# A change to a kernel

A Trainium2 kernel in raw Bass. Each change is traced through the code before it is run; then its result is given, and at the end why.

## The inputs

From the reference program:

~~~python
kernel_name = 'mk_adaln_d1_jaxref_r8_bd6605'
_drawn_inputs = setup_inputs
def setup_inputs(seed: int=0):
    np.random.seed(seed)
    _w = jnp.asarray
    def _L0_attn_setup():
        import jax, jax.numpy as jnp
        import numpy as np
        B, S, HID = (2, 256, 512)
        H, P, N, G, K = (128, 64, 128, 8, 4)
        INTER = H * P
        CONV_DIM = INTER + 2 * G * N
        CHUNK = 128
        EPS = 1e-05
        DT_MIN, DT_MAX = (0.0, 100.0)
        def _segsum(a):
            c = a.shape[-1]
            s = jnp.cumsum(a, axis=-1)
            diff = s[..., :, None] - s[..., None, :]
            mask = jnp.tril(jnp.ones((c, c), dtype=bool))
            return jnp.where(mask, diff, -jnp.inf)
        key = jax.random.key(seed)
        ks = jax.random.split(key, 4)
        proj = INTER + CONV_DIM + H
        return {'x': jax.random.normal(ks[0], (B, S, HID), jnp.float32), 'in_proj_w': jax.random.normal(ks[1], (proj, HID), jnp.float32) * 0.02, 'conv_w': jax.random.normal(ks[2], (CONV_DIM, 1, K), jnp.float32) * 0.2, 'conv_b': jnp.zeros((CONV_DIM,), jnp.float32), 'dt_bias': jnp.ones((H,), jnp.float32), 'A_log': jnp.log(jnp.arange(1, H + 1, dtype=jnp.float32)), 'D': jnp.ones((H,), jnp.float32), 'norm_w': jnp.ones((INTER,), jnp.float32), 'out_proj_w': jax.random.normal(ks[3], (HID, INTER), jnp.float32) * 0.02}
    _L0_attn_in = _L0_attn_setup()
    def _L0_ffn_setup():
        import jax, jax.numpy as jnp
        import numpy as np
        key = jax.random.key(seed)
        k1, k2, k3 = jax.random.split(key, 3)
        d_in, d_out = (512, 512)
        x = jax.random.normal(k1, (8, 128, d_in), dtype=jnp.float32)
        weight = jax.random.normal(k2, (d_out, d_in), dtype=jnp.float32) * (1.0 / np.sqrt(d_in))
        bias = jax.random.uniform(k3, (d_out,), dtype=jnp.float32, minval=-1.0 / np.sqrt(d_in), maxval=1.0 / np.sqrt(d_in))
        return {'x': x, 'weight': weight, 'bias': bias}
    _L0_ffn_in = _L0_ffn_setup()
    _L0_c = _w((lambda *s: np.random.randn(*s).astype(np.float32) * 0.05)(1, 512))
    _L0_wmod = _w((lambda *s: np.random.randn(*s).astype(np.float32) * 0.05)(512, 6 * 512) * 512 ** (-0.5))
    _d = {'L0_attn_x': _L0_attn_in['x'], 'L0_attn_in_proj_w': _L0_attn_in['in_proj_w'], 'L0_attn_conv_w': _L0_attn_in['conv_w'], 'L0_attn_conv_b': _L0_attn_in['conv_b'], 'L0_attn_dt_bias': _L0_attn_in['dt_bias'], 'L0_attn_A_log': _L0_attn_in['A_log'], 'L0_attn_D': _L0_attn_in['D'], 'L0_attn_norm_w': _L0_attn_in['norm_w'], 'L0_attn_out_proj_w': _L0_attn_in['out_proj_w'], 'L0_ffn_weight': _L0_ffn_in['weight'], 'L0_ffn_bias': _L0_ffn_in['bias'], 'L0_c': _L0_c, 'L0_wmod': _L0_wmod}
    _x0 = _d['L0_attn_x']
    _d['L0_attn_x'] = jax.random.normal(jax.random.fold_in(jax.random.key(seed), 1), (1, 1024, 512), dtype=_x0.dtype)
    del _x0
    return _d
def setup_inputs(seed=0):
    import zlib
    import numpy as np
    out = dict(_drawn_inputs(seed))
    spreads = {'L0_attn_conv_b': (0.0, 0.1),
     'L0_attn_dt_bias': (1.0, 0.6),
     'L0_attn_D': (1.0, 0.2),
     'L0_attn_norm_w': (1.0, 0.2)}
    factors = {'L0_attn_A_log': 8.0, 'L0_ffn_bias': 8.0}
    for name, (base, spread) in spreads.items():
        noise = np.random.default_rng([zlib.crc32(name.encode()), seed]).standard_normal(out[name].shape)
        drawn = base * np.exp(spread * noise) if base else spread * noise
        out[name] = jnp.asarray(drawn.astype(out[name].dtype))
    for name, factor in factors.items():
        out[name] = (out[name] * factor).astype(out[name].dtype)
    return out
~~~

## The kernel

This version passes the check below. Parts that the changes do not touch are left out, as marked.

~~~python
from contextlib import ExitStack
import concourse.bass as bass
from concourse import mybir
TOK, HID = 1024, 512
HEADS, HDIM, STATE = 128, 64, 128
GROUPS, TAPS, CHUNK = 8, 4, 128
INTER = HEADS * HDIM
NK = HID // 128
BLOCK = 512
NBLK = INTER // BLOCK
NCT = BLOCK // 128
BH = BLOCK // HDIM
HALF = 512
NZ = HALF // CHUNK
NT = TOK // 128
EPS = 1e-5
UPG = 4
FILLS0, FILLS = 11, 26
SROWS = 16
def adaln_mamba_ffn(nc: bass.Bass, x, w_in, w_out, blk_par, bc_par, dt_bias, a_log, c_col, w_mod,
                    w_ffn, b_ffn, ident_in, keep_in, rows_in, cols_in, sel_in, out):
    F, R, BF = mybir.dt.float32, mybir.dt.float32r, mybir.dt.bfloat16
    ALU, ACT = mybir.AluOpType, mybir.ActivationFunctionType
    ctx = ExitStack()
    with ctx:
        def sb(name, shape, dt=F):
            return ctx.enter_context(nc.sbuf_tensor(name, shape, dt))
        def sem(name):
            return ctx.enter_context(nc.semaphore(name))
        h_hi, h_lo = sb("h_hi", [128, NK, TOK], R), sb("h_lo", [128, NK, TOK], R)
        wx_hi, wx_lo = sb("wx_hi", [128, NCT, HID], R), sb("wx_lo", [128, NCT, HID], R)
        wg_hi, wg_lo = sb("wg_hi", [128, NCT, HID], R), sb("wg_lo", [128, NCT, HID], R)
        wo_hi, wo_lo = sb("wo_hi", [128, NCT, HID], R), sb("wo_lo", [128, NCT, HID], R)
        raw_w = sb("raw_w", [128, 2, HID])
        xc = sb("xc", [128, NCT, HALF])
        gate = sb("gate", [128, NCT, HALF])
        xdt = sb("xdt", [128, NZ, BLOCK])
        xw = sb("xw", [128, 2, BLOCK])
        prev = sb("prev", [128, NZ + 1, BLOCK])
        lm = sb("lm", [128, 4, HALF])
        ea = sb("ea", [128, 2, HALF])
        yt = sb("yt", [128, 2, HALF])
        sq = sb("sq", [128, HALF])
        ssq = sb("ssq", [128, HALF])
        g_hi, g_lo = sb("g_hi", [128, NCT, HALF], R), sb("g_lo", [128, NCT, HALF], R)
        acc = sb("acc", [128, NT, HID])
        bt = sb("bt", [128, TOK])
        craw = sb("craw", [128, TOK])
        ct = sb("ct", [128, TOK])
        cbm = sb("cbm", [128, TOK])
        part = sb("part", [128, 2, HID])
# ... lines 52 to 54 left out
        ident = sb("ident", [128, 128])
# ... lines 56 to 64 left out
        modc = sb("modc", [128, 6 * NK])
        small = sb("small", [128, 64])
        warm = sb("warm", [128, 1])
        mhalf = sb("mhalf", [128, NT])
        bn = sb("bn", [128, NT, 6])
        mv = sb("mv", [128, NT, 2])
        rs = sb("rs", [128, NT])
        bank = [ctx.enter_context(nc.psum_tensor(f"bank{i}", [128, 512], F)) for i in range(8)]
        def scratch(name, shape, dt=F):
            return nc.dram_tensor(name, shape, dt, kind="Internal").ap()
        rows_d = scratch("rows_d", (NBLK, 4, 8, TOK))
        neg_d = scratch("neg_d", (2, NBLK, 4, 2, NZ, 2, CHUNK))
        dtw_d = scratch("dtw_d", (NBLK, 128, 2, 2, NZ * BH))
        dec_d = scratch("dec_d", (2, NBLK, BH, NZ))
        part_d = scratch("part_d", (NT, 128, HID))
        d_x = [sem(f"d_x{i}") for i in range(NT)]
        d_const, d_raw = sem("d_const"), sem("d_raw")
        d_mod = [sem(f"d_mod{i}") for i in range(6)]
        d_scr = sem("d_scr")
        t_mod, t_dt, t_dtt = sem("t_mod"), sem("t_dt"), sem("t_dtt")
# ... lines 85 to 91 stand in the diff
                                                    sem("v_row"), sem("v_x1"))
        t_ffn, v_y, v_done, d_out = sem("t_ffn"), sem("v_y"), sem("v_done"), sem("d_out")
        d_w = [sem("d_w0"), sem("d_w1")]
        d_par = [sem("d_par0"), sem("d_par1")]
        d_bpar, d_bcpar = sem("d_bpar"), sem("d_bcpar")
        d_pout = [sem("d_pout0"), sem("d_pout1")]
        d_pin = [sem("d_pin0"), sem("d_pin1")]
        t_gate, t_x, t_bc = sem("t_gate"), sem("t_x"), sem("t_bc")
        t_xt, t_out, t_st, t_ss = sem("t_xt"), sem("t_out"), sem("t_st"), sem("t_ss")
        t_btr, t_cb = sem("t_btr"), sem("t_cb")
        t_diff, t_ea, t_yo, t_yd = sem("t_diff"), sem("t_ea"), sem("t_yo"), sem("t_yd")
        a_w, a_gate, a_tap, a_bctap = sem("a_w"), sem("a_gate"), sem("a_tap"), sem("a_bctap")
        a_silu, a_bcsilu, a_l = sem("a_silu"), sem("a_bcsilu"), sem("a_l")
        a_fall, a_ea, a_hi, a_sq = sem("a_fall"), sem("a_ea"), sem("a_hi"), sem("a_sq")
        v_conv, v_bcconv, v_tap, v_bclink = sem("v_conv"), sem("v_bcconv"), sem("v_taps"), sem("v_bctaps")
        v_xdt, v_xw, v_prev = sem("v_xdt"), sem("v_xw"), sem("v_prev")
        v_acc, v_accin, v_ss, v_var = sem("v_acc"), sem("v_accin"), sem("v_ss"), sem("v_gvar")
        v_cbm, v_bl, v_m, v_t1, v_t2, v_lo = (sem("v_cbm"), sem("v_bl"), sem("v_m"), sem("v_t1"), sem("v_t2"),
                                              sem("v_lo"))
        p_w, p_dec, p_t3, p_g, p_ss, p_rstd = (sem("p_w"), sem("p_dec"), sem("p_t3"), sem("p_g"), sem("p_ss"),
                                               sem("p_rstd"))
        UNITS = UPG * GROUPS
        def ge(eng, s, value):
            if not (isinstance(value, int) and value <= 0):
                eng.wait_ge(s, value)
        def toks(hf, z=0, n=NZ):
            return slice(hf * HALF + z * CHUNK, hf * HALF + (z + n) * CHUNK)
        def chunk(z):
            return slice(z * CHUNK, (z + 1) * CHUNK)
# ... lines 121 to 134 left out
        def flat(t, a, b):
            return t[:, a:b, :].rearrange("p a n -> p (a n)")
# ... lines 137 to 140 left out
        BC_TAPS = (0, 2, 7, 9)
        W_SLOTS = {"x": (wx_hi, wx_lo), "g": (wg_hi, wg_lo), "o": (wo_hi, wo_lo)}
# ... lines 143 to 146 left out
        PRO_FILLS = ([("o", 0, DT0), ("g", 0, B0), ("g", 1, C0)] + [("x", j, X0 + j) for j in range(NCT)]
                     + [("g", j, j) for j in range(NCT)])
        assert len(PRO_FILLS) == FILLS0
        def fills(g, c, phase, last):
            u, nb, hf = UPG * g + c, 2 * g + c // 2, c % 2
            if hf == 0:
                if phase == 0:
                    return []
                k0 = 0 if c == 0 else 12
# ... lines 156 to 158 left out
            if phase == 0:
                k0 = 4 if c == 1 else 18
# ... lines 161 to 164 left out
            k0 = 8 if c == 1 else 22
# ... lines 166 to 181 left out
        PRO_ITEMS = [("bc", m) for m in range(4)] + [("x", j) for j in range(NCT)]
        def gate_bank(c, z):
            return ((7, 0, 0, 1) if c == 0 else (1, 7, 1, 0))[z]
        def item_bank(i):
            return (0, 1, 7)[i % 3]
# ... lines 187 to 192 left out
        def _(sp):
            def fill(src, k, g):
                n = FILLS0 + FILLS * g + k
                s = (FILLS0 + k) % 2
                ge(sp, p_w, n - 1)
                sp.dma_start(raw_w[:, s, :], src).then_inc(d_w[s], 16)
            def w_src(kind, tile):
                return row(w_out if kind == "o" else w_in, tile)
            def unit_params(nb, hf):
                p = hf
                rsrc = row(rows_d, nb)
                for q in range(4):
                    sp.dma_start(rt[p][32 * q:32 * q + 4, :].bitcast(F), rsrc[q, 0:4, toks(hf)]).then_inc(d_par[p], 16)
                    sp.dma_start(rt[p][32 * q + 12:32 * q + 16, :].bitcast(F), rsrc[q, 4:8, toks(hf)]).then_inc(d_par[p], 16)
                nsrc = row(neg_d[hf], nb)
                for q in range(4):
                    sp.dma_start(lh[p][32 * q + 4:32 * q + 12, :].bitcast(F),
                                 nsrc[q].rearrange("m z i s -> (m z) (i s)")).then_inc(d_par[p], 16)
                wsrc = row(dtw_d, nb)
                sp.dma_start(dtw[:, p, :, :].rearrange("p w n -> p (w n)"),
                             wsrc[:, hf, :, :].rearrange("t w n -> t (w n)")).then_inc(d_par[p], 16)
                dsrc = row(dec_d[hf].rearrange("b h z -> b (h z)"), nb)
                sp.dma_start(dec[:, p, :], dsrc.partition_broadcast(128)).then_inc(d_par[p], 16)
            for dst, src in ((small[:, 0:NK], c_col), (ident[:, :], ident_in), (keep[:, :], keep_in),
# ... lines 217 to 258 stand in the diff
            ge(sp, v_dtt, 4)
            sp.dma_start(dtw_d.rearrange("b t f w n -> t b (f w n)"),
                         flat(xdt, 0, 4).rearrange("t (b n) -> t b n", b=NBLK)).then_inc(d_scr, 16)
# ... lines 262 to 269 stand in the diff
                    todo = fills(g, c, 0, last) + fills(g, c, 1, last)
                    def load_weights(some):
                        for kind, _, tile, k, _, _ in some:
                            fill(w_src(kind, tile), k, g)
                    load_weights(todo[:2])
                    if not (last and c == 3):
                        ge(sp, p_g, 4 * u)
                        unit_params(nb if hf == 0 else nb + 1, 1 - hf)
                    if hf == 0 and not (last and c == 2):
                        ge(sp, v_lo, 4 * u)
                        sp.dma_start(bpar[:, (c // 2 + 1) % 2, :], row(blk_par, nb + 1)).then_inc(d_bpar, 16)
                    if c == 1 and not last:
                        ge(sp, v_bcconv, 4 * (g + 1))
# ... lines 283 to 292 left out
            sp.dma_start(flat(xdt, 0, 4), w_ffn).then_inc(d_fin, 16)
            sp.dma_start(gate[:, 0, :], b_ffn.broadcast_to((128, HID))).then_inc(d_fin, 16)
            for t in range(NT):
                sp.dma_start((xc if t < 4 else prev)[:, t % 4, :], xt[t, :, :]).then_inc(d_xr[t], 16)
            ov = out.rearrange("(t p) n -> t p n", p=128)
            for t in range(NT):
                sp.wait_ge(v_done, t + 1)
                sp.dma_start(ov[t, :, :], acc[:, t, :]).then_inc(d_out, 16)
            sp.wait_ge(d_out, 16 * NT)
# ... lines 302 to 304 left out
        def _(te):
            def split_product(out_ap, whi, wlo, hhi, hlo, n=NK):
                for k in range(n):
                    nc.tensor.matmul(out_ap, whi(k), hhi(k), start=(k == 0), stop=False)
                    nc.tensor.matmul(out_ap, whi(k), hlo(k), start=False, stop=False)
                    last = nc.tensor.matmul(out_ap, wlo(k), hhi(k), start=False, stop=(k == n - 1))
                return last
            def in_proj(b, slots, j, hf):
                hi, lo = slots
                return split_product(bank[b][:, :], lambda k: hi[:, j, k * 128:(k + 1) * 128],
                                     lambda k: lo[:, j, k * 128:(k + 1) * 128],
                                     lambda k: h_hi[:, k, toks(hf)], lambda k: h_lo[:, k, toks(hf)])
            def build_h(s, tile):
                for i in range(2 * NK):
# ... lines 319 to 339 stand in the diff
            def project(item, b, hf):
                kind, j = item
                if kind == "bc":
                    in_proj(b, W_SLOTS["g"], j // 2, j % 2).then_inc(t_bc, 1)
                else:
                    in_proj(b, W_SLOTS["x"], j, hf).then_inc(t_x, 1)
            def item_done(item, nb, hf, gg):
                kind, j = item
                if kind == "bc":
                    return v_bcconv, 4 * gg + j + 1
                return v_conv, 4 * (2 * nb + hf) + j + 1
            te.wait_ge(a_c, 1)
            mod_columns((0, 1), 7)
            te.wait_ge(d_const, 16 * 5)
            build_h(ln_sems[0], lambda t: acc[:, t, :])
            te.wait_ge(p_w, 1)
# ... lines 356 to 363 stand in the diff
                else:
                    te.wait_ge(p_w, 4 + item[1])
                if i >= 3:
                    te.wait_ge(*item_done(PRO_ITEMS[i - 3], 0, 0, 0))
# ... lines 368 to 383 stand in the diff
                    te.wait_ge(a_ea, 4 * (u + 1))
                    te.wait_ge(v_t1, 4 * (u + 1))
                if z == 1:
                    te.wait_ge(v_t2, 4 * (u + 1))
                if z >= 2:
                    te.wait_ge(v_acc, 4 * u + z - 1)
                split_product(bank[4 + z % 2][:, :], lambda k: g_hi[:, k, chunk(z)], lambda k: g_lo[:, k, chunk(z)],
                              lambda k: wo_hi[:, k, :], lambda k: wo_lo[:, k, :], NCT).then_inc(t_out, 1)
            def sum_squares(u):
                te.wait_ge(p_ss, 3 * (u + 1))
                for z in range(NZ):
                    last = nc.tensor.matmul(bank[6][:, z:z + 1], ssq[:, chunk(z)], ones[:, 0:1],
                                            start=True, stop=True)
                last.then_inc(t_ss, 1)
# ... lines 398 to 406 left out
            def unit(g, c, last, first):
# ... lines 408 to 433 left out
                def exp_a(j):
                    if j == 0:
                        ge(te, v_acc, 4 * (u - 1) + 3)
# ... lines 437 to 440 left out
                def group_bc():
                    te.wait_ge(a_bcsilu, 2 * g + 2)
                    ge(te, a_fall, 8 * u)
                    if first:
                        te.wait_ge(v_dtt, 2)
                    for h2 in range(2):
                        for zz in range(NZ):
# ... lines 448 to 453 stand in the diff
                        for zz in range(NZ):
                            lst = nc.tensor.transpose(bank[6 + h2][:, chunk(zz)], bt[:, toks(h2, zz, 1)], ident[:, :])
                        lst.then_inc(t_btr, 1)
                def transposes(z):
                    if z == 0:
# ... lines 459 to 466 left out
                    for j in range(NCT):
                        lst = nc.tensor.transpose(bank[2 + z % 2][:, j * 128:(j + 1) * 128], xc[:, j, chunk(z)],
                                                  ident[:, :])
                    lst.then_inc(t_xt, 1)
# ... lines 471 to 513 left out
                for j in range(NCT):
# ... lines 515 to 525 left out
                    for z in range(1 - hf, NZ):
                        lst = nc.tensor.matmul(bank[6][:, chunk(z)], prev[:, slot(hf, z), j * 128:(j + 1) * 128],
# ... lines 528 to 534 left out
                    for z in range(NZ):
                        for i in range(2):
                            h = 2 * j + i
                            lst = nc.tensor.matmul(bank[5][64 * i:64 * i + 64, chunk(z)],
# ... lines 539 to 558 left out
            for v in range(2):
                te.wait_ge(a_gate if v == 0 else a_gate, 4 * UNITS)
                for k in range(NK):
                    te.wait_ge(v_diag, NK * v + k + 1)
                    lst = nc.tensor.matmul(bank[v][:, k * 128:(k + 1) * 128], ones[:, :], lm[:, v, k * 128:(k + 1) * 128],
# ... lines 564 to 569 left out
            for t in range(NT):
                te.wait_ge(ln_sems[1]["v_hlo"], NK * (t // NZ + 1))
# ... lines 572 to 575 left out
                for k in range(NK):
                    for hi in range(2):
                        lst = nc.tensor.matmul(bank[4 + t % 2][:, :], (h_hi, h_lo)[hi][:, k, t * 128:(t + 1) * 128],
# ... lines 579 to 582 left out
        def _(se):
            act = nc.scalar.activation
            def split_fill(kind, j, n, s, nth):
                se.wait_ge(d_w[s], 16 * nth)
                act(W_SLOTS[kind][0][:, j, :], raw_w[:, s, :], ACT.Copy).then_inc(a_w, 1)
            def unit_fill(f, g):
                kind, j, _, k, s, value = f
                ge(se, s, value)
                split_fill(kind, j, None, (FILLS0 + k) % 2, (FILLS0 + k) // 2 + 1 + FILLS // 2 * g)
            def tap(item, b, nb, hf, gg, parity):
                kind, j = item
                if kind == "bc":
                    se.wait_ge(t_bc, 4 * gg + j + 1)
                    m, h2 = j // 2, j % 2
                    if j == 0:
                        se.wait_ge(d_bcpar, 16 * (gg + 1))
                        ge(se, t_st, 14 * gg)
                    if h2 == 0:
                        act(bctail[:, m, :], bank[b][:, HALF - 3:HALF], ACT.Copy)
                    act((bt, craw)[m][:, toks(h2)], bank[b][:, :], ACT.Identity, bias=bcp(m, CONV_B),
                        scale=bcp(m, TAPS - 1)).then_inc(a_bctap, 1)
                    return
                v = 2 * nb + hf
                se.wait_ge(t_x, 4 * v + j + 1)
                if j == 0 and hf == 0:
                    se.wait_ge(d_bpar, 16 * (nb + 1))
                ge(se, v_t2, 4 * (v - 1) + j + 1)
                if hf == 0:
# ... lines 611 to 631 stand in the diff
            se.wait_ge(a_dt, 2)
# ... lines 633 to 662 stand in the diff
                s = z % 2
                if z >= 2:
                    se.wait_ge(v_acc, 4 * (u - 1) + z - 1)
                else:
                    se.wait_ge(v_acc, 4 * (u - 1))
                se.wait_ge(d_pout[s], 16 * 4 * (g1 + 1))
                se.dma_start(part[:, s, :], part_d[NZ * h1 + z]).then_inc(d_pin[s], 16)
            def store_part(u, h1, z):
                se.wait_ge(v_acc, 4 * (u - 1) + z + 1)
                se.dma_start(part_d[NZ * h1 + z], part[:, z % 2, :]).then_inc(d_pout[z % 2], 16)
            def silu_x(u, j):
                se.wait_ge(v_conv, 4 * u + j + 1)
                act(xc[:, j, :], xc[:, j, :], ACT.Silu).then_inc(a_silu, 1)
            def silu_b(g):
                se.wait_ge(v_bcconv, 4 * (g + 1))
                act(bt[:, :], bt[:, :], ACT.Silu).then_inc(a_bcsilu, 1)
            def silu_c(g):
                ge(se, t_yo, 4 * UPG * g)
                act(ct[:, :], craw[:, :], ACT.Silu).then_inc(a_bcsilu, 1)
            def silu_gate(u, c, z):
                se.wait_ge(t_gate, 4 * u + z + 1)
                ge(se, p_g, 4 * (u - 1) + z + 1)
                act(gate[:, z, :], bank[gate_bank(c, z)][:, :], ACT.Silu).then_inc(a_gate, 1)
# ... lines 686 to 776 left out
            def group(g, last, first):
                for c in range(UPG):
                    unit(g, c, last, first and c == 0)
# ... lines 780 to 782 left out
            group(GROUPS - 1, True, False)
            u = UNITS
            load_part(u, GROUPS - 1, 1, 0)
            load_part(u, GROUPS - 1, 1, 1)
            load_part(u, GROUPS - 1, 1, 2)
            load_part(u, GROUPS - 1, 1, 3)
# ... lines 789 to 795 stand in the diff
            tt, stt, ts = vec.tensor_tensor, vec.scalar_tensor_tensor, vec.tensor_scalar
            def normalise(s, tile, dst, ready):
                for t in range(NT):
                    ready(t)
                    vec.bn_stats(bn[:, t, :], tile(t)).then_inc(s["v_bn"], 1)
                    ve.wait_ge(s["v_bn"], t + 1)
                    vec.bn_aggr(mv[:, t, :], bn[:, t, :]).then_inc(s["v_mv"], 1)
                ve.wait_ge(s["v_mv"], NT)
                ts(rs[:, :], mv[:, :, 1], EPS, None, ALU.add).then_inc(s["v_var"], 1)
                ve.wait_ge(s["p_rs"], 1)
# ... lines 806 to 825 stand in the diff
                    m, h2 = j // 2, j % 2
                    dst, tl, w = (bt, craw)[m][:, toks(h2)], bctail[:, m, :], lambda k: bcp(m, k)
                    ve.wait_ge(a_bctap, 4 * gg + j + 1)
                    done, link, n0 = v_bcconv, v_bclink, 14 * gg + BC_TAPS[j]
                else:
                    v, h2 = 2 * nb + hf, hf
                    dst, tl, w = xc[:, j, :], tail[:, j, :], lambda k: par(parity, j, k)
                    ve.wait_ge(a_tap, 4 * v + j + 1)
                    done, link, n0 = v_conv, v_tap, taps_before(nb, hf, j)
                ps = bank[b]
                steps = [(slice(3 - k, HALF), ps[:, 0:HALF - 3 + k], k) for k in (2, 1, 0)]
                if h2:
                    steps += [(slice(0, 3 - k), tl[:, k:3], k) for k in (2, 1, 0)]
                for r, (at, src, k) in enumerate(steps):
                    if r:
                        ve.wait_ge(link, n0 + r)
                    stt(dst[:, at], src, w(k), dst[:, at], ALU.mult, ALU.add)\
                        .then_inc(done if r == len(steps) - 1 else link, 1)
            normalise(ln_sems[0], lambda t: acc[:, t, :], lambda t: acc[:, t, :],
                      lambda t: ve.wait_ge(d_x[t], 16))
# ... lines 846 to 853 stand in the diff
                step[0] += 1
                ins.then_inc(v_dtc, 1)
                ve.wait_ge(v_dtc, step[0])
            ve.wait_ge(a_c, 2)
            link(ts(small[:, 10:11], small[:, 10:11], -1.0, None, ALU.mult))
# ... lines 859 to 872 stand in the diff
            ve.wait_ge(v_dt, 1)
            link(ts(cbm[:, :], ct[:, :], small[:, 10:11], None, ALU.mult))
            ve.wait_ge(p_const, 2)
            for z in range(NT):
                lst = vec.tensor_tensor_scan(fx[:, chunk(z)], ones[:, :], cbm[:, chunk(z)], 0.0, ALU.mult, ALU.add)
            lst.then_inc(v_split, 1)
            ve.wait_ge(v_split, 2)
            def pro_items(lo, hi):
                for i in range(lo, hi):
# ... lines 882 to 905 stand in the diff
                if b1 == 0:
                    ge(ve, d_pout[s], 16 * (4 * g1 + 2 * h1 + z // 2))
                    vec.tensor_copy(part[:, s, :], bank[4 + s][:, :]).then_inc(v_acc, 1)
                    return
                ve.wait_ge(d_pin[s], 16 * (4 * g1 + 2 * h1 + z // 2 + 1))
                tt(part[:, s, :], bank[4 + s][:, :], part[:, s, :], ALU.add).then_inc(v_accin, 1)
# ... lines 912 to 915 left out
                o = acc[:, NZ * h1 + z, :]
                stt(o, part[:, s, :], rstd[:, h1, z:z + 1], o, ALU.mult, ALU.add).then_inc(v_acc, 1)
            def group_sums(u, g1, b1, h1):
                ve.wait_ge(t_ss, u)
                if b1 == 0:
                    vec.tensor_copy(ssv[:, h1, :], bank[6][:, 0:NZ]).then_inc(v_ss, 1)
                    return
                tt(ssv[:, h1, :], bank[6][:, 0:NZ], ssv[:, h1, :], ALU.add).then_inc(v_ss, 1)
                ve.wait_ge(v_ss, u)
                ts(rstd[:, h1, :], ssv[:, h1, :], 1.0 / (INTER // GROUPS), EPS, ALU.mult, ALU.add).then_inc(v_var, 1)
# ... lines 926 to 929 left out
            def unit(g, c, last, first):
# ... lines 931 to 951 left out
                for z in range(NZ):
# ... lines 953 to 959 left out
                    src = by_head(bank[2 + z % 2][:, :])
# ... lines 961 to 1025 left out
            ts(modc[:, 4 * NK:5 * NK], modc[:, 4 * NK:5 * NK], 1.0, None, ALU.add).then_inc(v_ga, 1)
            ve.wait_ge(t_yd, 4 * UNITS)
            for v in range(2):
                for k in range(NK):
                    ts(lm[:, v, k * 128:(k + 1) * 128], ident[:, :], c0[:, v * NK + k:v * NK + k + 1], None, ALU.mult)\
# ... lines 1031 to 1033 left out
            for v in range(2):
                ve.wait_ge(t_row, v + 1)
                vec.tensor_copy(xw[:, v, :], bank[v][:, :]).then_inc(v_row, 1)
            ve.wait_ge(v_acc, 4 * UNITS)
            ve.wait_ge(v_row, 2)
            def first_residual(t):
                link(tt(acc[:, t, :], acc[:, t, :], xw[:, 0, :], ALU.mult))
                ve.wait_ge(d_xr[t], 16)
# ... lines 1042 to 1050 stand in the diff
                o = yt[:, t % 2, :]
                if t == 0:
                    ve.wait_ge(ln_sems[1]["v_hlo"], 8)
                tt(o, bank[4 + t % 2][:, :], gate[:, 0, :], ALU.add).then_inc(v_y, 1)
                ve.wait_ge(v_y, t + 1)
                link(tt(o, o, xw[:, 1, :], ALU.mult))
                tt(acc[:, t, :], acc[:, t, :], o, ALU.add).then_inc(v_done, 1)
        @block.gpsimd
        def _(po):
            tt = nc.gpsimd.tensor_tensor
            def lower(kind, j, s, value):
                po.wait_ge(a_w, value)
                hi, lo = W_SLOTS[kind]
                tt(lo[:, j, :], raw_w[:, s, :], hi[:, j, :].bitcast(F), ALU.subtract).then_inc(p_w, 1)
            def unit_fill(f, g):
                kind, j, _, k, _, _ = f
                lower(kind, j, (FILLS0 + k) % 2, FILLS0 + FILLS * g + k + 1)
# ... lines 1068 to 1086 stand in the diff
            def unit(g, c, last, first):
                u, nb, hf = UPG * g + c, 2 * g + c // 2, c % 2
                sb0 = states_before(nb, hf)
                todo = by_step(fills(g, c, 0, last))
                for z in range(NZ):
                    if z >= 1 - hf and z < NZ - hf:
                        if z == 1 - hf:
                            po.wait_ge(d_par[hf], 224 * (nb + 1))
                            ge(po, t_yo, 4 * u)
                        po.wait_ge(v_prev, sb0 + z)
                        d = dec[:, hf, :].rearrange("p (h z) -> p z h", h=BH)[:, z, :]
                        tt(prev[:, slot(hf, z + 1), :].rearrange("p (h c) -> p h c", h=BH),
                           prev[:, slot(hf, z), :].rearrange("p (h c) -> p h c", h=BH),
                           d.unsqueeze(2).broadcast_to((128, BH, HDIM)), ALU.mult).then_inc(p_dec, 1)
                    if z == 0 and not first and c in (0, 3):
# ... lines 1102 to 1106 left out
                def add_squares(j):
                    po.wait_ge(a_sq, 4 * u + j + 1)
# ... lines 1109 to 1130 left out
            po.wait_ge(ln_sems[1]["v_var"], 1)
            tt(rs[:, :], rs[:, :], mhalf[:, :], ALU.pow).then_inc(ln_sems[1]["p_rs"], 1)
def kernel(L0_attn_x, L0_attn_in_proj_w, L0_attn_conv_w, L0_attn_conv_b, L0_attn_dt_bias, L0_attn_A_log,
# ... lines 1134 to 1149 left out
    w_mod = np.asarray(L0_wmod).reshape(NK, 128, 6, HID).transpose(2, 1, 0, 3).reshape(6, 128, NK * HID)
# ... lines 1151 to 1177 left out
~~~

## The check

Each version is built for the chip and then run in the instruction-level simulator with its race detector on. The run must end, and the outputs must be finite and agree with the reference within bounds. A version can fail by a data race, a semaphore race, a deadlock, NaN or inf, wrong values, a read of memory that it has not written, or a refusal by the build. The simulator fills memory that was never written with NaN and refuses most reads of bytes that still belong to an earlier tile.

## Change 1, to the kernel above

~~~diff
--- before.py
+++ after.py
@@ -85,7 +85,7 @@
         a_c, a_const, a_dt = sem("a_c"), sem("a_const"), sem("a_dt")
         v_modc, v_dt, v_dtt, v_split, v_dtc = sem("v_modc"), sem("v_dt"), sem("v_dtt"), sem("v_split"), sem("v_link")
         p_const, p_zero = sem("p_const"), sem("p_zero")
-        ln_sems = [{k: sem(f"{k}{i}") for k in ("v_bn", "v_mv", "v_var", "p_rs", "v_xn", "t_h", "v_h", "a_h", "v_hlo")}
+        ln_sems = [{k: sem(f"{k}{i}") for k in ("v_bn", "v_mv", "v_var", "p_rs", "v_xn", "t_h", "a_n", "a_h", "v_hlo")}
                    for i in range(2)]
         d_fin, d_xr = sem("d_fin"), [sem(f"d_xr{i}") for i in range(NT)]
         t_row, a_sign, v_ga, v_diag, v_row, v_x1 = (sem("t_row"), sem("a_sign"), sem("v_ga"), sem("v_diag"),
@@ -217,42 +217,52 @@
                              (small[:, 8:9], dt_bias), (small[:, 9:10], a_log)):
                 sp.dma_start(dst, src).then_inc(d_const, 16)
             xt = x.rearrange("(t p) n -> t p n", p=128)
+            mods = [flat(xdt, 0, 4), flat(gate, 0, 4), flat(prev, 0, 4), flat(lm, 0, 4), flat(acc, 0, 4), flat(acc, 4, 8)]
+            def load_mod(v):
+                sp.dma_start(mods[v], w_mod[v, :, :]).then_inc(d_mod[v], 16)
+            def pro_fill(n):
+                kind, j, tile = PRO_FILLS[n]
+                fill(w_src("x", tile), n - FILLS0, 0)
+            load_mod(0)
             for t in range(NT):
+                if t == 4:
+                    load_mod(1)
                 sp.dma_start(acc[:, t, :], xt[t, :, :]).then_inc(d_x[t], 16)
-            mods = [flat(xdt, 0, 4), flat(gate, 0, 4), flat(xc, 0, 4), None, flat(prev, 0, 4), flat(lm, 0, 4)]
-            def load_mod(v):
-                if mods[v] is None:
-                    sp.dma_start(bt[:, :], w_mod[v, :, 0:TOK]).then_inc(d_mod[v], 16)
-                    sp.dma_start(craw[:, :], w_mod[v, :, TOK:2 * TOK]).then_inc(d_mod[v], 16)
-                else:
-                    sp.dma_start(mods[v], w_mod[v, :, :]).then_inc(d_mod[v], 16)
-            load_mod(0)
-            load_mod(1)
+            pro_fill(0)
+            pro_fill(1)
             sp.dma_start(ct[:, 0:HALF], rows_in).then_inc(d_raw, 16)
             sp.dma_start(ct[:, HALF:HALF + 256], cols_in).then_inc(d_raw, 16)
             sp.dma_start(ct[:, HALF + 256:HALF + 384], sel_in).then_inc(d_raw, 16)
             sp.dma_start(bpar[:, 0, :], blk_par[0]).then_inc(d_bpar, 16)
             sp.dma_start(bcpar[:, :], bc_par[0]).then_inc(d_bcpar, 16)
-            for v in range(2, 6):
-                load_mod(v)
-            def pro_fill(n):
-                kind, j, tile = PRO_FILLS[n]
-                fill(w_src("x", tile), n - FILLS0, 0)
-            for n in range(7):
+            pro_fill(2)
+            pro_fill(3)
+            load_mod(2)
+            load_mod(3)
+            for n in range(4, 9):
+                pro_fill(n)
+            sp.wait_ge(ln_sems[0]["t_h"], 8)
+            load_mod(4)
+            load_mod(5)
+            for n in range(9, FILLS0):
                 pro_fill(n)
             hrow = rows_d.rearrange("b q (w i m) t -> w m i (b q) t", w=2, i=2)
             pairs = ((flat(g_hi, 0, 2), flat(g_hi, 2, 4)), (flat(wo_hi, 2, 4), flat(wo_lo, 2, 4)))
-            ge(sp, v_split, 3)
-            for w in range(2):
+            def store_rows(w):
                 for m in range(2):
                     for i in range(2):
                         sp.dma_start(hrow[w, m, i], pairs[w][m][i:HEADS:2, :].bitcast(F)).then_inc(d_scr, 16)
+            sp.wait_ge(v_split, 3)
+            sp.wait_ge(a_dt, 9)
+            store_rows(0)
             for m in range(2):
                 src = flat(g_lo, 2 * m, 2 * m + 2).bitcast(F)
                 for f in range(2):
                     for i in range(2):
                         sp.dma_start(neg_d[f, :, :, m, :, i, :].rearrange("b q z s -> (b q) z s"),
                                      src[i:HEADS:2, toks(f)].rearrange("p (z s) -> p z s", z=NZ)).then_inc(d_scr, 16)
+            sp.wait_ge(v_split, 4)
+            store_rows(1)
             for f in range(2):
                 sp.dma_start(dec_d[f].rearrange("b h z -> (b h) z"),
                              small[:, 48 + NZ * f:48 + NZ * (f + 1)]).then_inc(d_scr, 16)
@@ -262,8 +272,6 @@
             sp.wait_ge(d_scr, 16 * 19)
             sp.wait_ge(a_const, 5)
             unit_params(0, 0)
-            for n in range(7, FILLS0):
-                pro_fill(n)
             def group(g, last):
                 for c in range(UPG):
                     u, nb, hf = UPG * g + c, 2 * g + c // 2, c % 2
@@ -319,21 +327,18 @@
                     hf, k = i // NK, i % NK
                     if k == 0:
                         te.wait_ge(s["v_xn"], NZ * (hf + 1))
-                    ge(te, s["v_h"], i - 3)
+                    ge(te, s["a_n"], i - 3)
                     for z in range(NZ):
                         last = nc.tensor.transpose(bank[i % 4][:, chunk(z)],
                                                    tile(NZ * hf + z)[:, k * 128:(k + 1) * 128], ident[:, :])
                     last.then_inc(s["t_h"], 1)
             def mod_columns(vs, b):
                 for v in vs:
-                    te.wait_ge(d_mod[v], 32 if v == 3 else 16)
+                    te.wait_ge(d_mod[v], 16)
+                    t, k0 = ((xdt, 0), (gate, 0), (prev, 0), (lm, 0), (acc, 0), (acc, 4))[v]
                     for m in range(NK):
                         for k in range(NK):
-                            o = k * HID + m * 128
-                            if v == 3:
-                                wm = (bt if k < 2 else craw)[:, o % TOK:o % TOK + 128]
-                            else:
-                                wm = (xdt, gate, xc, None, prev, lm)[v][:, k, m * 128:(m + 1) * 128]
+                            wm = t[:, k0 + k, m * 128:(m + 1) * 128]
                             last = nc.tensor.matmul(bank[b][:, v * NK + m:v * NK + m + 1], wm,
                                                     small[:, 4 + k:5 + k], start=(k == 0), stop=(k == NK - 1))
                 last.then_inc(t_mod, 1)
@@ -356,8 +361,17 @@
             for hf in range(2):
                 te.wait_ge(ln_sems[0]["v_hlo"], NK * (hf + 1))
                 in_proj(4 + hf, W_SLOTS["o"], 0, hf).then_inc(t_dt, 1)
-            te.wait_ge(ln_sems[0]["v_h"], 8)
-            mod_columns((2, 3, 4, 5), 6)
+            te.wait_ge(ln_sems[0]["a_n"], 8)
+            def to_tokens(w):
+                te.wait_ge(v_dt, 1 + w)
+                src = (ct, flat(part, 0, 2))[w]
+                for hf in range(2):
+                    if w == 1:
+                        te.wait_ge(a_dt, 2)
+                    for z in range(NZ):
+                        last = nc.tensor.transpose(bank[2 + 2 * w + hf][:, chunk(z)],
+                                                   src[:, toks(hf, z, 1)], ident[:, :])
+                    last.then_inc(t_dtt, 1)
             for i, item in enumerate(PRO_ITEMS):
                 if item[0] == "bc":
                     te.wait_ge(p_w, 2 + item[1] // 2)
@@ -368,16 +382,11 @@
                 if i == 2:
                     te.wait_ge(v_modc, 2)
                 project(item, item_bank(i), 0)
+                if i == 2:
+                    to_tokens(0)
                 if i == 4:
-                    for w, src in enumerate((ct, flat(part, 0, 2))):
-                        te.wait_ge(v_dt, 1 + w)
-                        for hf in range(2):
-                            if w == 1:
-                                te.wait_ge(a_dt, 2)
-                            for z in range(NZ):
-                                last = nc.tensor.transpose(bank[2 + 2 * w + hf][:, chunk(z)],
-                                                           src[:, toks(hf, z, 1)], ident[:, :])
-                            last.then_inc(t_dtt, 1)
+                    to_tokens(1)
+            mod_columns((2, 3, 4, 5), 6)
             def out_proj(u, z):
                 if z == 0:
                     te.wait_ge(v_lo, 4 * (u + 1))
@@ -448,6 +457,8 @@
                             lst = nc.tensor.matmul(bank[2 + h2][:, chunk(zz)], bt[:, toks(h2, zz, 1)],
                                                    ct[:, toks(h2, zz, 1)], start=True, stop=True)
                         lst.then_inc(t_cb, 1)
+                    if first:
+                        te.wait_ge(v_modc, 3)
                     ge(te, v_t1, 4 * u)
                     te.wait_ge(a_gate, 4 * u + 1)
                     for h2 in range(2):
@@ -611,21 +622,31 @@
                     act(tail[:, j, :], bank[b][:, HALF - 3:HALF], ACT.Copy)
                 act(xc[:, j, :], bank[b][:, :], ACT.Identity, bias=par(parity, j, CONV_B),
                     scale=par(parity, j, TAPS - 1)).then_inc(a_tap, 1)
-            def split_h(s):
+            def scale_h(s, scale, shift):
                 for i in range(2 * NK):
-                    se.wait_ge(s["v_h"], i + 1)
+                    se.wait_ge(s["t_h"], i + 1)
+                    if i >= 2:
+                        se.wait_ge(s["v_hlo"], i - 1)
+                    act(yt[:, i % 2, :], bank[i % 4][:, :], ACT.Identity, scale=scale(i % NK), bias=shift(i % NK))\
+                        .then_inc(s["a_n"], 1)
+                    se.wait_ge(s["a_n"], i + 1)
                     act(h_hi[:, i % NK, toks(i // NK)], yt[:, i % 2, :], ACT.Copy).then_inc(s["a_h"], 1)
             se.wait_ge(d_const, 16 * 5)
             act(small[:, 4:8], small[:, 0:4], ACT.Silu).then_inc(a_c, 1)
             act(small[:, 10:11], small[:, 9:10], ACT.Exp).then_inc(a_c, 1)
+            split_fill("o", 0, 0, 0, 1)
+            split_fill("g", 0, 1, 1, 1)
             se.wait_ge(d_raw, 48)
             for dst, src in ((rt[0], ct[:, 0:HALF]), (rt[1], ct[:, 0:HALF]), (lh[0], ct[:, HALF:HALF + 256]),
                              (lh[1], ct[:, HALF:HALF + 256]), (sel, ct[:, HALF + 256:HALF + 384])):
                 act(dst[:, :], src, ACT.Copy).then_inc(a_const, 1)
-            split_fill("o", 0, 0, 0, 1)
-            for n in range(1, 3):
-                split_fill("g", n - 1, n, n % 2, n // 2 + 1)
-            split_h(ln_sems[0])
+            def pro_split(lo, hi):
+                for n in range(lo, hi):
+                    kind, j, _ = PRO_FILLS[n]
+                    split_fill(kind, j, n, n % 2, n // 2 + 1)
+            pro_split(2, 3)
+            se.wait_ge(v_modc, 2)
+            scale_h(ln_sems[0], lambda k: modc[:, NK + k:NK + k + 1], lambda k: modc[:, k:k + 1])
             for hf in range(2):
                 se.wait_ge(t_dt, hf + 1)
                 act(cbm[:, toks(hf)], bank[4 + hf][:, :], ACT.Identity, bias=small[:, 8:9]).then_inc(a_dt, 1)
@@ -633,30 +654,32 @@
             act(flat(ea, 0, 2), cbm[:, :], ACT.Abs).then_inc(a_dt, 1)
             se.wait_ge(a_dt, 3)
             act(flat(ea, 0, 2), flat(ea, 0, 2), ACT.Exp, scale=-1.0).then_inc(a_dt, 1)
-            for n in range(3, 7):
-                split_fill("x", n - 3, n, n % 2, n // 2 + 1)
             se.wait_ge(v_split, 1)
             act(flat(part, 0, 2), flat(yt, 0, 2), ACT.Ln).then_inc(a_dt, 1)
-            se.wait_ge(t_mod, 2)
-            for i, item in enumerate(PRO_ITEMS):
-                tap(item, item_bank(i), 0, 0, 0, 0)
-                if i == 1:
-                    se.wait_ge(v_split, 2)
-                    act(flat(yt, 0, 2), flat(xw, 0, 2), ACT.Exp).then_inc(a_dt, 1)
-                    for z in range(NT):
-                        lst = act(ea[:, z // 4, chunk(z % 4)], xw[:, z // 4, chunk(z % 4)], ACT.Exp, scale=-1.0,
-                                  bias=xw[:, z // 4, (z % 4 + 1) * 128 - 1:(z % 4 + 1) * 128])
-                    lst.then_inc(a_dt, 1)
-                    act(flat(g_hi, 0, 2), flat(xw, 0, 2), ACT.Copy).then_inc(a_dt, 1)
-                    se.wait_ge(a_dt, 8)
-                    act(flat(g_lo, 0, 2), flat(g_hi, 0, 2).bitcast(F), ACT.Copy, scale=-1.0).then_inc(a_dt, 1)
-                    se.wait_ge(a_dt, 6)
-                    act(flat(wo_hi, 2, 4), flat(yt, 0, 2), ACT.Copy).then_inc(a_dt, 1)
-                    act(small[:, 48:56], flat(yt, 0, 2)[:, CHUNK - 1:TOK:CHUNK], ACT.Copy).then_inc(a_dt, 1)
-            for n in range(7, FILLS0):
-                if n < 9:
-                    se.wait_ge(t_bc, 2 * (n - 6))
-                split_fill("g", n - 7, n, n % 2, n // 2 + 1)
+            def pro_tap(i):
+                tap(PRO_ITEMS[i], item_bank(i), 0, 0, 0, 0)
+            pro_split(3, 5)
+            pro_tap(0)
+            pro_tap(1)
+            pro_split(5, 7)
+            pro_tap(2)
+            se.wait_ge(v_split, 2)
+            act(flat(g_hi, 0, 2), flat(xw, 0, 2), ACT.Copy).then_inc(a_dt, 1)
+            for z in range(NT):
+                lst = act(ea[:, z // 4, chunk(z % 4)], xw[:, z // 4, chunk(z % 4)], ACT.Exp, scale=-1.0,
+                          bias=xw[:, z // 4, (z % 4 + 1) * 128 - 1:(z % 4 + 1) * 128])
+            lst.then_inc(a_dt, 1)
+            act(flat(yt, 0, 2), flat(xw, 0, 2), ACT.Exp).then_inc(a_dt, 1)
+            se.wait_ge(a_dt, 6)
+            act(flat(g_lo, 0, 2), flat(g_hi, 0, 2).bitcast(F), ACT.Copy, scale=-1.0).then_inc(a_dt, 1)
+            se.wait_ge(a_dt, 8)
+            act(flat(wo_hi, 2, 4), flat(yt, 0, 2), ACT.Copy).then_inc(a_dt, 1)
+            act(small[:, 48:56], flat(yt, 0, 2)[:, CHUNK - 1:TOK:CHUNK], ACT.Copy).then_inc(a_dt, 1)
+            for i in range(3, 8):
+                pro_tap(i)
+                if i == 4:
+                    se.wait_ge(t_bc, 4)
+                    pro_split(7, FILLS0)
             def part_at(g, c):
                 return (g - 1, 1, 1) if c == 0 else (g, (c - 1) // 2, (c - 1) % 2)
             def load_part(u, g1, h1, z):
@@ -789,7 +812,9 @@
             se.wait_ge(d_fin, 32)
             se.wait_ge(t_out, 4 * UNITS)
             act(flat(wo_hi, 0, 4), flat(xdt, 0, 4), ACT.Sign).then_inc(a_sign, 1)
-            split_h(ln_sems[1])
+            se.wait_ge(v_ga, 1)
+            scale_h(ln_sems[1], lambda k: modc[:, 4 * NK + k:4 * NK + k + 1],
+                    lambda k: modc[:, 3 * NK + k:3 * NK + k + 1])
         @block.vector
         def _(ve):
             vec = nc.vector
@@ -806,20 +831,11 @@
                 for t in range(NT):
                     ts(dst(t), tile(t), mv[:, t, 0:1], rs[:, t:t + 1], ALU.subtract, ALU.mult)\
                         .then_inc(s["v_xn"], 1)
-            def scale_h(s, scale, shift):
+            def lower_h(s):
                 for i in range(2 * NK):
-                    hf, k = i // NK, i % NK
-                    ve.wait_ge(s["t_h"], i + 1)
-                    if i >= 2:
-                        ve.wait_ge(s["a_h"], i - 1)
-                        ve.wait_ge(s["v_hlo"], i - 1)
-                    ts(yt[:, i % 2, :], bank[i % 4][:, :], scale(k), shift(k), ALU.mult, ALU.add)\
-                        .then_inc(s["v_h"], 1)
-                    for n in ([i - 1] if i else []) + ([i] if i == 2 * NK - 1 else []):
-                        ve.wait_ge(s["a_h"], n + 1)
-                        ve.wait_ge(s["v_h"], n + 1)
-                        o = (slice(None), n % NK, toks(n // NK))
-                        tt(h_lo[o], yt[:, n % 2, :], h_hi[o].bitcast(F), ALU.subtract).then_inc(s["v_hlo"], 1)
+                    ve.wait_ge(s["a_h"], i + 1)
+                    o = (slice(None), i % NK, toks(i // NK))
+                    tt(h_lo[o], yt[:, i % 2, :], h_hi[o].bitcast(F), ALU.subtract).then_inc(s["v_hlo"], 1)
             def conv(item, b, nb, hf, gg, parity):
                 kind, j = item
                 if kind == "bc":
@@ -846,8 +862,7 @@
             ve.wait_ge(t_mod, 1)
             vec.tensor_copy(modc[:, 0:NK], bank[7][:, 0:NK]).then_inc(v_modc, 1)
             ts(modc[:, NK:2 * NK], bank[7][:, NK:2 * NK], 1.0, None, ALU.add).then_inc(v_modc, 1)
-            ve.wait_ge(v_modc, 2)
-            scale_h(ln_sems[0], lambda k: modc[:, NK + k:NK + k + 1], lambda k: modc[:, k:k + 1])
+            lower_h(ln_sems[0])
             fe, fy, fp, fx = flat(ea, 0, 2), flat(yt, 0, 2), flat(part, 0, 2), flat(xw, 0, 2)
             step = [0]
             def link(ins):
@@ -859,14 +874,13 @@
             ve.wait_ge(a_dt, 4)
             ts(fy, fe, 1.0, None, ALU.add).then_inc(v_split, 1)
             ve.wait_ge(v_split, 1)
+            link(ts(fx, fy, -1.0, None, ALU.add))
+            link(stt(fx, fy, 1.0, fx, ALU.is_equal, ALU.add))
+            link(vec.reciprocal(fx, fx))
+            link(tt(fx, fe, fx, ALU.mult))
             ve.wait_ge(a_dt, 5)
-            link(ts(fy, fy, -1.0, None, ALU.add))
-            link(ts(fx, fy, 0.0, None, ALU.is_equal))
-            tt(fp, fp, fx, ALU.add)
-            link(tt(fy, fy, fx, ALU.add))
-            link(vec.reciprocal(fy, fy))
-            link(tt(fp, fp, fy, ALU.mult))
-            link(tt(fp, fp, fe, ALU.mult))
+            link(stt(fp, fy, 1.0, fp, ALU.is_equal, ALU.add))
+            link(tt(fp, fp, fx, ALU.mult))
             ve.wait_ge(a_const, 5)
             link(stt(ct[:, :], cbm[:, :], 0.0, fp, ALU.max, ALU.add))
             ts(ct[:, :], ct[:, :], 100.0, 0.0, ALU.min, ALU.max).then_inc(v_dt, 1)
@@ -882,24 +896,27 @@
                     conv(PRO_ITEMS[i], item_bank(i), 0, 0, 0, 0)
             ve.wait_ge(d_bpar, 16)
             ve.wait_ge(d_bcpar, 16)
-            pro_items(0, 2)
+            pro_items(0, 1)
+            ve.wait_ge(a_dt, 6)
+            link(tt(flat(g_hi, 2, 4), fx, flat(g_hi, 0, 2).bitcast(F), ALU.subtract))
+            ts(flat(g_lo, 2, 4), flat(g_hi, 2, 4).bitcast(F), -1.0, None, ALU.mult).then_inc(v_split, 1)
             ve.wait_ge(a_dt, 7)
             tt(fp, fe, ct[:, :], ALU.mult).then_inc(v_dt, 1)
-            ve.wait_ge(a_dt, 8)
-            link(tt(flat(g_hi, 2, 4), fx, flat(g_hi, 0, 2).bitcast(F), ALU.subtract))
-            link(ts(flat(g_lo, 2, 4), flat(g_hi, 2, 4).bitcast(F), -1.0, None, ALU.mult))
             ve.wait_ge(a_dt, 11)
             tt(flat(wo_lo, 2, 4), fy, flat(wo_hi, 2, 4).bitcast(F), ALU.subtract).then_inc(v_split, 1)
-            ve.wait_ge(t_mod, 2)
-            vec.tensor_copy(modc[:, 2 * NK:6 * NK], bank[6][:, 2 * NK:6 * NK]).then_inc(v_modc, 1)
-            pro_items(2, 5)
-            for w in range(2):
+            def keep_tokens(w):
                 for hf in range(2):
                     ve.wait_ge(t_dtt, 2 * w + hf + 1)
                     dst = flat(xdt, 0, 4).rearrange("t (b f w z h) -> t f w z b h", b=NBLK, f=2, w=2, z=NZ)
                     vec.tensor_copy(dst[:, hf, w], bank[2 + 2 * w + hf][:, :].rearrange("t (z b h) -> t z b h", z=NZ, b=NBLK))\
                         .then_inc(v_dtt, 1)
+            pro_items(1, 3)
+            keep_tokens(0)
+            pro_items(3, 5)
+            keep_tokens(1)
             pro_items(5, 8)
+            ve.wait_ge(t_mod, 2)
+            vec.tensor_copy(modc[:, 2 * NK:6 * NK], bank[6][:, 2 * NK:6 * NK]).then_inc(v_modc, 1)
             def accumulate(u, g1, b1, h1, z):
                 s = z % 2
                 ve.wait_ge(t_out, 4 * (u - 1) + z + 1)
@@ -1042,9 +1059,7 @@
                 link(tt(acc[:, t, :], acc[:, t, :], (xc if t < 4 else prev)[:, t % 4, :], ALU.add))
             normalise(ln_sems[1], lambda t: acc[:, t, :], lambda t: (xc if t < 4 else prev)[:, t % 4, :],
                       first_residual)
-            ve.wait_ge(v_ga, 1)
-            scale_h(ln_sems[1], lambda k: modc[:, 4 * NK + k:4 * NK + k + 1],
-                    lambda k: modc[:, 3 * NK + k:3 * NK + k + 1])
+            lower_h(ln_sems[1])
             ve.wait_ge(d_fin, 32)
             for t in range(NT):
                 ve.wait_ge(t_ffn, t + 1)
@@ -1068,19 +1083,13 @@
             nc.gpsimd.memset(mhalf[:, :], -0.5).then_inc(p_const, 1)
             nc.gpsimd.memset(ones[:, :], 1.0).then_inc(p_const, 1)
             po.wait_ge(p_const, 1)
-            for n in range(3):
+            po.wait_ge(ln_sems[0]["v_var"], 1)
+            tt(rs[:, :], rs[:, :], mhalf[:, :], ALU.pow).then_inc(ln_sems[0]["p_rs"], 1)
+            for n in range(FILLS0):
                 kind, j, _ = PRO_FILLS[n]
                 lower(kind, j, n % 2, n + 1)
-            po.wait_ge(ln_sems[0]["v_var"], 1)
-            tt(rs[:, :], rs[:, :], mhalf[:, :], ALU.pow).then_inc(ln_sems[0]["p_rs"], 1)
-            for n in range(3, 7):
-                kind, j, _ = PRO_FILLS[n]
-                lower(kind, j, n % 2, n + 1)
-            po.wait_ge(ln_sems[0]["t_h"], 8)
+            po.wait_ge(t_mod, 2)
             nc.gpsimd.memset(flat(acc, 0, NT), 0.0).then_inc(p_zero, 1)
-            for n in range(7, FILLS0):
-                kind, j, _ = PRO_FILLS[n]
-                lower(kind, j, n % 2, n + 1)
             def group_rstd(g1, h1):
                 po.wait_ge(v_var, 2 * g1 + h1 + 1)
                 tt(rstd[:, h1, :], rstd[:, h1, :], mhalf[:, 0:NZ], ALU.pow).then_inc(p_rstd, 1)
~~~

### Trace

1. Inventory in diff order.
- `ln_sems`: key `v_h` becomes `a_n`.
- sp: mod tiles now sit in xdt, gate, prev, lm, acc[0:4], acc[4:8]. Loads and fills are reordered, with a `t_h` wait before loads 4 and 5. Row stores are split on `v_split` 3, `a_dt` 9 and `v_split` 4, and the late fills move ahead.
- te: `build_h` waits `a_n`. `mod_columns` 2..5 (bank 6) moves after all eight items, `to_tokens` is split, and `group_bc` gains `v_modc` 3.
- se: it now does scale and shift into yt, and splits, taps and dt activations are reordered.
- ve: `lower_h`, a new log1p sequence, a new item order, and a later modc copy.
- po: pow comes first, then 11 lowers, then the acc memset after `t_mod` 2.

2. Shapes of the mod tiles. Each has NK*HID = 2048 columns. acc[:,0:4,:] and acc[:,4:8,:] are 4*512 each; prev has five slots and four are used. The reader uses `t[:, k0 + k, m * 128:...]`, so for v=5 k=3 it reads acc slot 7. Names and offsets match `mods`.

3. Does loading mods 4 and 5 overwrite acc while x is needed? `sp.wait_ge(ln_sems[0]["t_h"], 8)` follows all 8 groups of transposes, each behind `v_xn`, after the `d_x` waits. Nothing else reads x from acc but Vector's `normalise`, whose reads `v_xn` covers. The memset waits `t_mod` 2, whose last matmul follows all reads of acc, and matmuls complete in order. Later accumulation reaches acc through t_out, which descends from po's `p_g` work behind the memset.

4. prev, lm and gate. gate is read before `t_mod` 1; its first printed writer, `silu_gate`, waits `t_gate`, later on te. `p_dec` writes prev only after `v_prev`. Writers of lm and the first `v_prev` writer stand in left-out lines; their names (t_diff, t_st) tie them to te work issued after mod_columns. xdt gets `keep_tokens` after ve has waited `t_mod` 1. The old occupants xc, bt and craw are now free, so early taps into them meet no mod data.

5. `scale_h` by hand. i=0: waits t_h 1, reads bank 0, writes yt[0], a_n 1, waits it, writes h_hi, a_h 1. ve waits a_h 1, v_hlo 1. i=1 uses yt[1]. i=2 waits v_hlo 1 before rewriting yt[0]; that implies a_h 1. i=7 waits v_hlo 6, covering i=5. te at i=4 needs a_n >= 1 before rewriting bank 0, and at i=7 a_n >= 4 for bank 3. There is no cycle and no bank shared. modc is read after `v_modc` 2.

6. Fills. Fill n waits p_w n-1: fills 0 and 1 are free, fill 2 needs p_w 1, fill 10 needs p_w 9. po waits `v_var` first, which needs only d_x, already issued. se splits 0 and 1, then d_raw, then split 2; the d_raw loads are issued before fill 2. Split thresholds n//2+1: n=2 gives 32 on d_w[0], n=10 gives 96. Only one DMA per slot is outstanding. Splits 7..10 overwrite wg after `t_bc` 4, and po's lowers follow a_w.

7. Could the new prologue order cycle? te: items 0 and 1 need p_w 2 and item 2 needs p_w 3, then `to_tokens(0)` needs v_dt 1. v_dt 1 needs a_dt 5, which se reaches with no te item. Item 3 needs v_bcconv 1, from `pro_items(0, 1)` before any a_dt 6 wait. se passes taps 0..2 (t_bc 3), v_split 2, then a_dt 6..11. ve continues to v_split 4 and converts items 1 and 2. Item 4 needs v_bcconv 2; `to_tokens(1)` needs v_dt 2. Item 5 needs v_bcconv 3. ve's `keep_tokens(0)` needs t_dtt 2, already issued. Item 6 needs v_bcconv 4 and item 7 needs v_conv 1, both from `pro_items(3, 5)`. Splits 7..10 at se i=4 rely on sp fills 9 and 10, gated by t_h 8 only. mod_columns then needs d_mod 2..5, issued by then. No cycle appears.

8. a_dt renumbering: 1,2 cbm; 3 Abs; 4 Exp; 5 Ln; 6 g_hi; 7 ea; 8 yt; 9 g_lo; 10 wo_hi; 11 small. ve's g_hi use waits 6, the fe product 7, wo_lo 11. se waits 6 before g_lo and 8 before wo_hi and small. sp's first stores wait v_split 3 (upper halves) and a_dt 9 (lower). v_split 4 follows ve's wait on 11, covering wo_hi, wo_lo and small. Stores count 4+8+4+2+1 = 19, matching `16 * 19`.

9. Does se's yt Exp overwrite data still read? ve's last fy read precedes v_split 2, which se awaits; Ln on yt is a_dt 5, which ve awaited too. ea likewise: fe's readers are before v_split 2. The first `fy` write follows a_dt 4, after all a_h reads of yt.

10. The log1p algebra: fx = y-1, plus 1 if y equals 1, inverted, times e; fp = ln y, plus 1 if y equals 1; the product is ln(y)*e/(y-1), or e when y is 1. It equals the old value. Every dependent step is linked.

11. Bank 6 now holds mod columns when unit 0 starts. `if first: te.wait_ge(v_modc, 3)` stands before the btr transposes into banks 6 and 7. ve copies after `pro_items(5, 8)`, needing only t_mod 2. Earlier unit-0 uses of bank 6, if any, are left out; the printed yo and sum-of-squares uses come later in the dataflow. Banks 2 and 3 keep v_dtt 2. Bank 7 for item 2 keeps v_modc 2.

12. ct: to_tokens(0) reads it while silu_c later overwrites it. silu_b waits v_bcconv 4, and conv of item 3 now follows keep_tokens(0), hence t_dtt 2. If silu_c follows silu_b, the order is stronger than before; the call order is left out.

13. Second norm: se writes yt after t_h 1, which needs v_xn, so ve's earlier reads are finished; `t_out` at 4*UNITS implies v_lo. `v_ga` 1 covers the +1 on modc. ve's final yt writes follow v_hlo 8, which implies a_h 8. Scale and bias as [128,1] fp32 pointers are legal for ScalarE reading PSUM.

14. Weighing: no printed line yields a fault. The riskiest new access is bank 6 living into unit 0, closed by the `v_modc` 3 wait; next is acc as mod storage, closed by `t_h` 8 and `t_mod` 2. Residual doubt rests on left-out unit lines. The forecast is a pass.

Verdict before the run: it passes the check (chance of passing: 86 in 100).

### Result

The version passed the check.

## Why change 1 passed

A near version failed with a data race:

~~~text
PsumBankConflict: PSUM bank conflict (core 0): PE WRITE(bank6) and the earlier DVE READ(bank6) both use PSUM bank 6, partitions 0-31, and nothing orders them: the earlier instruction is DVE instruction #93 and engine PE is only synchronized with DVE instructions through #89.
Prior Instruction I-7460 : DVE TensorCopy wait:S[t_mod]>=2 out=[dt.float32@modc_set+8:[[24, 128], [1, 16]]] in=[dt.float32@bank6_set+8:[[512, 128], [1, 16]]]  update:S[v_modc]++1
[cut]
~~~

From that version to this one:

~~~diff
--- before.py
+++ after.py
@@ -458,4 +458,6 @@
                                                    ct[:, toks(h2, zz, 1)], start=True, stop=True)
                         lst.then_inc(t_cb, 1)
+                    if first:
+                        te.wait_ge(v_modc, 3)
                     ge(te, v_t1, 4 * u)
                     te.wait_ge(a_gate, 4 * u + 1)
~~~

The risk is bank 6. In the earlier kernel `mod_columns((2, 3, 4, 5), 6)` ran before the items. Vector copied the bank out before `pro_items(2, 5)`, so te's later `item_done` wait for item 2 (`v_bcconv` 3, at i=5) also covered that copy.

The change puts the matmuls after all eight items and makes the copy the last prologue Vector step, after `pro_items(5, 8)`. No item wait covers it now. `group_bc` then writes `bank[6 + h2]` with transposes of `bt`. The new `if first: te.wait_ge(v_modc, 3)` holds those writes until the copy has incremented `v_modc` a third time.

The near version lacks only these two lines. Its message names the read: DVE #93, the TensorCopy from bank 6 that waits `t_mod` >= 2 and updates `v_modc`. PE was synchronized only through #89. The line naming the PE instruction is cut from the message; it is likely the first `t_btr` transpose.

The rule comes from the message, and the PSUM skill page agrees: two engines on one bank and quadrant must be ordered. That page says the chip raises an error rather than stalling. Vector's copy waits for te's `t_mod` 2, and te's next write waits for the copy, so no cycle arises there.

The trace in hindsight. The forecast was right. Step 11 decided it: it found bank 6 alive into unit 0 and closed it with `v_modc` 3, the line whose absence failed the near version.

Step 7 has one false phrase: fills 9 and 10 "gated by t_h 8 only". `ge(sp, p_w, n - 1)` also makes them wait for `p_w` 8 and 9, as step 6's own rule gives. Those counts need the lowers of fills 7 and 8, whose splits se reaches, so no cycle follows.

Step 3 (the link from `p_g` to `t_out`), step 4 (writers of lm and prev), step 11 (other early uses of bank 6) and step 12 (call order) rested on left-out lines. The pass settles these for the simulator only.

To carry over. When a change moves a PSUM evacuation later on its engine, check whether the next writer of that bank was ordered only through increments that followed the old copy, and find a wait that the moved copy itself now satisfies.
